# A change to a kernel

A Trainium2 kernel in raw Bass. Each change is traced through the code before it is run; then its result is given, and at the end why.

## The inputs

From the reference program:

~~~python
kernel_name = 'mk_adj_ffn_d4_adj_256_5ec9c3'
~~~

The reference program's inputs, by name, type and shape:

~~~text
x: float32 [1024, 256]
adj: int32 [1024, 1024]
L0_gnn_neigh: float32 [1024, 256]
L0_gnn_edge_emb: float32 [100000, 32]
L0_gnn_Wx1: float32 [256, 32]
L0_gnn_bx1: float32 [32]
L0_gnn_Wx2: float32 [32, 32]
L0_gnn_bx2: float32 [32]
L0_gnn_Wn1: float32 [256, 32]
L0_gnn_bn1: float32 [32]
L0_gnn_Wn2: float32 [32, 32]
L0_gnn_bn2: float32 [32]
L0_gnn_We: float32 [32, 32]
L0_gnn_be: float32 [32]
L0_gnn_Wv: float32 [256, 128]
L0_gnn_bv: float32 [128]
L0_gnn_Wfe: float32 [32, 128]
L0_gnn_bfe: float32 [128]
L0_gnn_Wfx: float32 [256, 128]
L0_gnn_bfx: float32 [128]
L0_ffn_gate_w: float32 [256, 16]
L0_ffn_gate_b: float32 [16]
L0_ffn_w1: float32 [16, 256, 512]
L0_ffn_b1: float32 [16, 512]
L0_ffn_w2: float32 [16, 512, 256]
L0_ffn_b2: float32 [16, 256]
L0_ffn_gamma: float32 [256]
L0_ffn_beta: float32 [256]
L1_gnn_W: float32 [256, 256]
L1_gnn_a_src: float32 [4, 64]
L1_gnn_a_dst: float32 [4, 64]
L1_ffn_gate_w: float32 [256, 8]
L1_ffn_gate_b: float32 [8]
L1_ffn_W1: float32 [8, 256, 512]
L1_ffn_b1: float32 [8, 512]
L1_ffn_W2: float32 [8, 512, 256]
L1_ffn_b2: float32 [8, 256]
L2_gnn_w1: float32 [256, 256]
L2_gnn_w2: float32 [256, 256]
L2_gnn_w3: float32 [256, 256]
L2_gnn_bias: float32 [256]
L2_ffn_Wr: float32 [256, 8]
L2_ffn_W1s: float32 [256, 1024]
L2_ffn_b1s: float32 [1024]
L2_ffn_W2s: float32 [1024, 256]
L2_ffn_b2s: float32 [256]
L2_ffn_W1p: float32 [8, 256, 1024]
L2_ffn_b1p: float32 [8, 1024]
L2_ffn_W2p: float32 [8, 1024, 256]
L2_ffn_b2p: float32 [8, 256]
L3_gnn_W: float32 [256, 256]
L3_gnn_a: float32 [512, 1]
L3_gnn_wtrans: float32 [512, 256]
L3_ffn_gate_w: float32 [256, 16]
L3_ffn_gate_b: float32 [16]
L3_ffn_w1: float32 [16, 256, 512]
L3_ffn_w2: float32 [16, 256, 512]
L3_ffn_w3: float32 [16, 512, 256]
~~~

## The kernel

This version passes the check below. Parts that the changes do not touch are left out, as marked.

~~~python
import concourse.bass as bass
from concourse import mybir
from contextlib import ExitStack
P = 128
N = 1024
NT = N // P
D = 256
DC = D // P
EPS = 1e-5
MASKED = -1e30
UN_NARROW, UN_WIDE = 4, 2
def build(nc, A, out, stop=99):
    F32, BF16, I32, U32 = mybir.dt.float32, mybir.dt.bfloat16, mybir.dt.int32, mybir.dt.uint32
    F32R = mybir.dt.float32r
    ALU, ACT, AX = mybir.AluOpType, mybir.ActivationFunctionType, mybir.AxisListType
    def max_tiles(experts):
        return (2 * N + experts * (P - 1)) // P
    def loop_tiles(experts, first, un):
        return -(-(first + max_tiles(experts)) // un) * un
    SLOTS = max(loop_tiles(16, 0, UN_NARROW), loop_tiles(8, NT, UN_WIDE)) * P
    xn_rows = nc.dram_tensor("xn_rows", [N, D], F32, kind="Internal").ap()
    OWN = 2 * N
    y_rows = nc.dram_tensor("y_rows", [OWN + SLOTS, D], F32, kind="Internal").ap()
    top = ExitStack()
    with top:
        def keep(name, shape, dt=F32):
            return top.enter_context(nc.sbuf_tensor(name, shape, dt))
        x = keep("x", [P, NT, D])
        xn = keep("xn", [P, NT, D + 1])
        xnT = keep("xnT", [P, DC, N])
        neg = keep("neg", [P, NT, N])
        ident = keep("ident", [P, P])
        ones_b = keep("ones_b", [P, P], BF16)
        before_b = keep("before_b", [P, P], BF16)
        iota_128 = keep("iota_128", [P, NT])
        iota_uns, lane_rows, turn_rows, part_rows = ({un: keep(f"{name}{un}", [P, 32]) for un in (UN_NARROW, UN_WIDE)}
                                                     for name in ("iota_un", "lane_row", "turn_row", "part_row"))
        before_e = keep("before_e", [P, 16, 16])
        stats = keep("stats", [P, NT, 6])
        mean_var = keep("mean_var", [P, NT, 2])
        rstd = keep("rstd", [P, NT, 1])
        power = keep("power", [P, NT, 1])
        wts = keep("wts", [P, 2, NT])
        etab = keep("etab", [1, 32], I32)
        more = keep("more", [1, 1], I32)
        table = keep("table", [P, 32 + UN_NARROW], U32)
        dest = keep("dest", [P, 32], U32)
        own = keep("own", [P, 32])
        iota_row = keep("iota_row", [P, P])
        iota_p = keep("iota_p", [P, 1])
        token_row, side_row = keep("token_row", [P, 2, NT]), keep("side_row", [P, 2, NT])
        lg = keep("lg", [P, NT, 16])
        v8 = keep("v8", [P, NT, 8])
        i8 = keep("i8", [P, NT, 8], U32)
        sems = []
        class Phase:
            def __init__(self, name):
                self.name, self.ctx = name, ExitStack()
            def __enter__(self):
                return self
            def sb(self, name, shape, dt=F32):
                return self.ctx.enter_context(nc.sbuf_tensor(f"{self.name}_{name}", shape, dt))
            def ps(self, name, shape, dt=F32):
                return self.ctx.enter_context(nc.psum_tensor(f"{self.name}_{name}", shape, dt))
            def sem(self, name):
                sems.append(nc.alloc_semaphore(f"{self.name}_{name}"))
                return sems[-1]
            def block(self):
                return self.ctx.enter_context(nc.Block(no_gpsimd_drain=True))
            def __exit__(self, *a):
                return self.ctx.__exit__(*a)
        def linker(eng, sem):
            count = [0]
            def link(ins):
                count[0] += 1
                ins.then_inc(sem, 1)
                eng.wait_ge(sem, count[0])
            return link
        def bc(ap, shape):
            return ap.to_broadcast(shape)
        def norm_gpsimd(pool, var_ready, rstd_ready):
            pool.wait_ge(var_ready, 1)
            nc.gpsimd.tensor_scalar(mean_var[:, :, 1:2], mean_var[:, :, 1:2], EPS, None, ALU.add)\
                .then_inc(rstd_ready, 1)
            pool.wait_ge(rstd_ready, 1)
            nc.gpsimd.tensor_tensor(rstd[:, :, :], mean_var[:, :, 1:2], power[:, :, :], ALU.pow)\
                .then_inc(rstd_ready, 1)
        def norm_vector(dve, link, var_ready, rstd_ready, xn_ready):
            for t in range(NT):
                ins = nc.vector.bn_stats(out=stats[:, t, :], in_=x[:, t, :])
            link(ins)
            for t in range(NT):
                ins = nc.vector.bn_aggr(out=mean_var[:, t, :], in_=stats[:, t, :])
            ins.then_inc(var_ready, 1)
            dve.wait_ge(rstd_ready, 2)
            for t in range(NT):
                nc.vector.tensor_scalar(xn[:, t, 0:D], x[:, t, :], mean_var[:, t, 0:1], rstd[:, t, :],
                                        ALU.subtract, ALU.mult).then_inc(xn_ready, 1)
        def rouse(ps, count):
            for n in range(count):
                nc.tensor.matmul(ps, ones_b[:, :], ones_b[:, :], start=True, stop=True)
        def norm_tensor(pe, tps, xn_ready, tp_ready, xnT_ready, idle=0):
            rouse(tps[1][:, 0, :], idle)
            for t in range(NT):
                pe.wait_ge(xn_ready, t + 1)
                if t >= 2:
                    pe.wait_ge(xnT_ready, t - 1)
                for c in range(DC):
                    ins = nc.tensor.transpose(tps[t % 2][:, c, :], xn[:, t, c * P:(c + 1) * P], ident[:, :])
                ins.then_inc(tp_ready, 1)
        def norm_scalar(act, tps, tp_ready, xnT_ready):
            for t in range(NT):
                act.wait_ge(tp_ready, t + 1)
                nc.scalar.activation(xnT[:, :, t * P:(t + 1) * P], tps[t % len(tps)][:, :, :], ACT.Copy)\
                    .then_inc(xnT_ready, 1)
        class Front:
# ... lines 117 to 141 left out
            def invert(self, pool, t):
# ... lines 143 to 145 left out
                pool.wait_ge(self.raised, t + 1)
                nc.gpsimd.tensor_tensor(rstd[:, t, :], mean_var[:, t, 1:2], power[:, t, :], ALU.pow)\
                    .then_inc(self.rstd_ready, 1)
            def norm(self, dve, t):
# ... lines 150 to 186 left out
        def constants(ph, neighT, neigh_loaded):
# ... lines 188 to 194 left out
            def _(sp):
                sp.dma_start(x[:, :, :], A["x"].rearrange("(t p) d -> p t d", p=P)).then_inc(loaded, 16)
                sp.dma_start(neighT[:, :, :], A["neighT"].rearrange("(c p) n -> p c n", p=P))\
                    .then_inc(neigh_loaded, 16)
                sp.wait_ge(loaded, 16)
            @block.gpsimd
            def _(pool):
                link = linker(pool, made)
                link(nc.gpsimd.memset(ident[:, :], 0.0))
                nc.gpsimd.affine_select(out=ident[:, :], in_=ident[:, :], compare_op=ALU.not_equal, fill=1.0,
                                        base=0, pattern=[[-1, P]], channel_multiplier=1)
                link(nc.gpsimd.memset(before_b[:, :], 1.0))
                nc.gpsimd.affine_select(out=before_b[:, :], in_=before_b[:, :], compare_op=ALU.is_gt, fill=0.0,
                                        base=0, pattern=[[1, P]], channel_multiplier=-1)
                nc.gpsimd.iota(iota_i[:, :], pattern=[[1, P]], base=0, channel_multiplier=0)
                link(nc.gpsimd.iota(iota_pi[:, :], pattern=[[1, 1]], base=0, channel_multiplier=1))
            @block.vector
            def _(dve):
                link = linker(dve, made_v)
                nc.vector.memset(ones_b[:, :], 1.0)
                nc.vector.memset(table[:, :], 0)
                nc.vector.memset(power[:, :, :], -0.5)
                nc.vector.memset(xn[:, :, D:D + 1], 1.0)
                dve.wait_ge(made, 3)
                nc.vector.tensor_copy(iota_p[:, :], iota_pi[:, :])
                for un in (UN_NARROW, UN_WIDE):
                    nc.vector.tensor_scalar(lane_i[un][:, :], iota_i[:, 0:32], un - 1, None, ALU.bitwise_and)
                    nc.vector.tensor_scalar(turn_i[un][:, :], iota_i[:, 0:32], un.bit_length() - 1, None,
                                            ALU.logical_shift_right)
                link(nc.vector.tensor_copy(iota_row[:, :], iota_i[:, :]))
                for k in range(2):
                    nc.vector.tensor_scalar(token_row[:, k, :], iota_row[:, 0:NT], float(P), None, ALU.mult)
                    nc.vector.memset(side_row[:, k, :], float((k + 1) * N))
                link(nc.vector.tensor_scalar(own[:, :], iota_row[:, 0:32], float(P), float(OWN), ALU.mult, ALU.add))
                nc.vector.tensor_scalar(own[:, :], own[:, :], iota_p[:, :], None, ALU.add)
                nc.vector.tensor_scalar(iota_128[:, :], iota_row[:, 0:NT], float(P), None, ALU.mult)
                for un in (UN_NARROW, UN_WIDE):
                    nc.vector.tensor_copy(lane_rows[un][:, :], lane_i[un][:, :])
                    nc.vector.tensor_copy(turn_rows[un][:, :], turn_i[un][:, :])
                    nc.vector.tensor_scalar(part_rows[un][:, :], iota_row[:, 0:32], 1.0 / un, None, ALU.mult)
                    nc.vector.tensor_scalar(iota_uns[un][:, :], iota_row[:, 0:32], float(un), None, ALU.mult)
                nc.vector.tensor_tensor(before_e[:, :, :], bc(iota_row[:, 0:16].unsqueeze(1), [P, 16, 16]),
                                        bc(iota_row[:, 0:16].unsqueeze(2), [P, 16, 16]), ALU.is_lt)
        def attention(block, ph, heads, slope, lowest, rows, rest, values, width, finish,
# ... lines 239 to 254 left out
            def _(sp):
                extra["sync"](sp)
# ... lines 257 to 295 left out
            def _(pool):
                link = linker(pool, pool_done)
                if "pool" in extra:
                    extra["pool"](pool)
                for u in range(units):
                    c = slice(u, u + 1)
                    pool.wait_ge(maxed, u + 1)
                    link(nc.gpsimd.tensor_scalar(bent[:, c], gm[:, c], -slope, rest[:, c], ALU.mult, ALU.add))
                    link(nc.gpsimd.tensor_scalar(b1[:, c], gm[:, c], -1.0, bent[:, c], ALU.mult,
                                                 ALU.max if lowest(u) else ALU.min))
                    nc.gpsimd.tensor_tensor(b2[:, c], b1[:, c], rest[:, c], ALU.subtract).then_inc(biased, 1)
                    if "pool_step" in extra:
                        extra["pool_step"](u, pool)
                if "pool_end" in extra:
                    extra["pool_end"](pool)
            @block.scalar
            def _(act):
                if "scalar" in extra:
                    extra["scalar"](act)
                def slope_of(u):
                    act.wait_ge(biased, u + 1)
                    if u >= 4:
                        act.wait_ge(shifted, u - 3)
                    nc.scalar.activation(t2[u % 4][:, :], g[u % 4][:, :], ACT.Identity, bias=b2[:, u:u + 1],
                                         scale=slope).then_inc(sloped, 1)
                def exp_of(u):
                    for hf in range(2):
                        act.wait_ge(turned, 2 * u + hf + 1)
                        if u >= 2 and hf == 0:
                            act.wait_ge(weighed, u - 1)
                        q = slice(hf * NT // 2, (hf + 1) * NT // 2)
                        nc.scalar.activation(pT[u % 2][:, q, :], tp[u % deep][:, q, :], ACT.Exp)\
                            .then_inc(exped, 1)
                ahead = 1
                slope_of(0)
                if "scalar_early" in extra:
                    slope_of(1)
                    extra["scalar_early"](act)
                    ahead = 2
                for u in range(ahead, units + 3):
                    if u >= 3:
                        exp_of(u - 3)
                    if u < units:
                        slope_of(u)
                    if "scalar_step" in extra:
                        extra["scalar_step"](u, act)
                if "scalar_end" in extra:
                    extra["scalar_end"](act)
# ... lines 344 to 381 left out
        def attend(block, ph, front, heads, slope, lowest, rows, rest, values, width, finish, scores, done, free=0,
                   settle=None, more=(), group=1):
            units = NT * heads
            def turn_at(t):
                return max(done(t) + 2, free)
            def place_at(t):
                return max(done(t) + 3, free + 1)
            def logits_at(t):
                return max(done(t) + 4, free + 2)
            def rank_at(t):
                return logits_at(t) + 1
# ... lines 393 to 447 left out
            def pool_step(u, pool):
                for t in range(NT):
                    if done(t) == u:
                        front.invert(pool, t)
# ... lines 452 to 455 left out
            def sync(sp):
                front.load(sp)
                front.store(sp)
# ... lines 459 to 465 left out
        def graph0(gate_of):
            HID, OUT, ED = 32, 128, 32
            with Phase("g0") as ph:
# ... lines 469 to 471 left out
                X_LO, N_LO = slice(HID, 2 * HID), slice(2 * HID, 3 * HID)
                V = ph.sb("V", [P, NT, OUT + 1])
                f01 = ph.sb("f01", [P, 2, OUT])
                with Phase("p0") as pp:
# ... lines 476 to 513 left out
                    ALL = 16 * len(loads)
                    @blk.sync
                    def _(sp):
                        for dst, src in loads:
                            sp.dma_start(dst, src).then_inc(loaded, 16)
                        for t in range(NT):
                            sp.dma_start(adj[:, t, :], A["adj"][t * P:(t + 1) * P, :]).then_inc(adj_loaded[t], 16)
                        for dst, src in again:
                            sp.dma_start(dst, src).then_inc(again_loaded, 16)
                        sp.wait_ge(loaded, ALL)
                        sp.wait_ge(neigh_loaded, 16)
                        sp.wait_ge(again_loaded, 16 * len(again))
# ... lines 526 to 569 left out
                    def _(pool):
                        norm_gpsimd(pool, var_ready, rstd_ready)
                    @blk.scalar
                    def _(act):
                        norm_scalar(act, tps, tp_ready, xnT_ready)
                        act.wait_ge(loaded, ALL)
                        for n, (t, ps) in enumerate(((tx, psA), (tn, psB))):
                            act.wait_ge(mm, n + 1)
                            nc.scalar.activation(t[:, :].rearrange("p (a b) -> p a b", a=2), ps[0:HID, :, :],
                                                 ACT.Tanh, bias=cols[0:HID, 2 * n:2 * n + 1]).then_inc(tanhed, 1)
                        act.wait_ge(again_loaded, 16 * len(again))
                        for n, (t, ps) in enumerate(((xa, psA), (na, psB))):
                            act.wait_ge(mm, 3 + n)
                            nc.scalar.activation(t[:, :].rearrange("p (a b) -> p a b", a=2), ps[0:3 * HID, :, :],
                                                 ACT.Identity, bias=cols[:, 2 * n + 1:2 * n + 2]).then_inc(rounded, 1)
                        act.wait_ge(mm, 5)
                        nc.scalar.activation(eatt[:, :], psA[0:2 * HID, 0, 0:2], ACT.Tanh, bias=cols[0:2 * HID, 4:5])\
                            .then_inc(tanhed, 1)
# ... lines 588 to 627 left out
                S = [ph.ps(f"S{n}", [P, 2, 512]) for n in range(2)]
                r = ph.sb("r", [P, NT])
                has = ph.sb("has", [P, NT])
# ... lines 631 to 650 left out
        def graph1(gate_of):
            H, DH, SLOPE = 4, 64, 0.2
            with Phase("g1") as ph:
                rest = ph.sb("rest", [P, NT, H])
                dst = ph.sb("dst", [P, H, N])
                V = ph.sb("V", [P, NT, H, DH + 1])
                with Phase("p1") as pp:
                    hT = pp.sb("hT", [P, DC, N])
                    w = pp.sb("w", [P, DC, D])
                    a_src = pp.sb("a_src", [P, DC, H])
                    a_dst = pp.sb("a_dst", [P, H, 1])
                    a_dstb = pp.sb("a_dstb", [P, H, P])
                    tps = [pp.ps(f"tps{n}", [P, DC, P]) for n in range(2)]
                    ps = [pp.ps(f"ps{n}", [P, 512]) for n in range(4)]
                    loaded, zeroed = pp.sem("loaded"), pp.sem("zeroed")
                    var_ready, rstd_ready = pp.sem("var_ready"), pp.sem("rstd_ready")
                    xn_ready, tp_ready, xnT_ready = pp.sem("xn"), pp.sem("tp"), pp.sem("xnT")
                    vd, mm, copied, spread = pp.sem("vd"), pp.sem("mm"), pp.sem("copied"), pp.sem("spread")
                    blk = pp.block()
                    ALL = 16 * (1 + 2 * H)
                    @blk.sync
                    def _(sp):
                        sp.dma_start(w[:, :, :], A["L1_gnn_WT"].rearrange("(c p) n -> p c n", p=P)).then_inc(loaded, 16)
                        sp.wait_ge(zeroed, 1)
                        for h in range(H):
                            part = slice(h % 2 * DH, (h % 2 + 1) * DH)
                            sp.dma_start(a_src[part, h // 2, h:h + 1], A["L1_gnn_a_src"][h, :].unsqueeze(1))\
                                .then_inc(loaded, 16)
                            sp.dma_start(a_dst[part, h, :], A["L1_gnn_a_dst"][h, :].unsqueeze(1)).then_inc(loaded, 16)
                        sp.wait_ge(loaded, ALL)
                    @blk.tensor
                    def _(pe):
                        norm_tensor(pe, tps, xn_ready, tp_ready, xnT_ready, 56)
                        pe.wait_ge(loaded, ALL)
                        pe.wait_ge(xnT_ready, NT)
                        n = 0
                        for fc in range(DC):
                            for hf in range(2):
                                for c in range(DC):
                                    ins = nc.tensor.matmul(ps[n % 4][:, :], w[:, c, fc * P:(fc + 1) * P],
                                                           xnT[:, c, hf * 512:(hf + 1) * 512],
                                                           start=(c == 0), stop=(c == DC - 1))
                                ins.then_inc(mm, 1)
                                n += 1
                        for t in range(NT):
                            pe.wait_ge(copied, n - 3)
                            for c in range(DC):
                                ins = nc.tensor.matmul(ps[n % 4][:, 0:D], xnT[:, c, t * P:(t + 1) * P], w[:, c, :],
                                                       start=(c == 0), stop=(c == DC - 1))
                            ins.then_inc(mm, 1)
                            n += 1
                        pe.wait_ge(spread, 1)
                        for h in range(H):
                            for hf in range(2):
                                pe.wait_ge(copied, n - 3)
                                nc.tensor.matmul(ps[n % 4][:, :], a_dstb[:, h, :], hT[:, h // 2, hf * 512:(hf + 1) * 512],
                                                 start=True, stop=True).then_inc(mm, 1)
                                n += 1
                        pe.wait_ge(copied, n - 3)
                        for t in range(NT):
                            for fc in range(DC):
                                ins = nc.tensor.matmul(ps[n % 4][:, t * H:(t + 1) * H], hT[:, fc, t * P:(t + 1) * P],
                                                       a_src[:, fc, :], start=(fc == 0), stop=(fc == DC - 1))
                        ins.then_inc(mm, 1)
                    @blk.gpsimd
                    def _(pool):
                        norm_gpsimd(pool, var_ready, rstd_ready)
                    @blk.scalar
                    def _(act):
                        norm_scalar(act, tps, tp_ready, xnT_ready)
                    @blk.vector
                    def _(dve):
                        link = linker(dve, vd)
                        nc.vector.memset(a_src[:, :, :], 0.0)
                        nc.vector.memset(a_dst[:, :, :], 0.0).then_inc(zeroed, 1)
                        norm_vector(dve, link, var_ready, rstd_ready, xn_ready)
                        nc.vector.memset(V[:, :, :, DH:DH + 1], 1.0)
                        dve.wait_ge(loaded, ALL)
                        nc.vector.tensor_copy(a_dstb[:, :, :], bc(a_dst[:, :, :], [P, H, P])).then_inc(spread, 1)
                        n = 0
                        for fc in range(DC):
                            for hf in range(2):
                                dve.wait_ge(mm, n + 1)
                                nc.vector.tensor_copy(hT[:, fc, hf * 512:(hf + 1) * 512], ps[n % 4][:, :])\
                                    .then_inc(copied, 1)
                                n += 1
                        for t in range(NT):
                            dve.wait_ge(mm, n + 1)
                            nc.vector.tensor_copy(V[:, t, :, 0:DH],
                                                  ps[n % 4][:, 0:D].rearrange("p (h d) -> p h d", h=H)).then_inc(copied, 1)
                            n += 1
                        for h in range(H):
                            for hf in range(2):
                                dve.wait_ge(mm, n + 1)
                                nc.vector.tensor_copy(dst[:, h, hf * 512:(hf + 1) * 512], ps[n % 4][:, :])\
                                    .then_inc(copied, 1)
                                n += 1
                        dve.wait_ge(mm, n + 1)
                        src = ps[n % 4][:, 0:NT * H].rearrange("p (t h) -> p t h", h=H)
                        nc.vector.tensor_scalar(rest[:, :, :], src, 1.0 - SLOPE, None, ALU.mult).then_inc(copied, 1)
                r, part = ph.sb("r", [P, NT, H, 1]), [ph.sb(f"part{n}", [P, H, DH]) for n in range(2)]
                tp = ph.ps("front_tp", [P, DC, P])
                psl = ph.ps("front_psl", [P, NT, gate_of[0]])
                front = Front(ph, *gate_of, [tp[:, :, :]], psl)
                block = ph.block()
                def finish(t, dve, link, o, gm):
                    link(nc.vector.reciprocal(r[:, t, :, :], o[:, :, DH:DH + 1]))
                    link(nc.vector.tensor_tensor(part[t % 2][:, :, :], o[:, :, 0:DH], bc(r[:, t, :, :], [P, H, DH]), ALU.mult))
                    return nc.vector.tensor_tensor(x[:, t, :], x[:, t, :], part[t % 2][:, :, :].rearrange("p h d -> p (h d)"),
                                                   ALU.add)
                attend(block, ph, front, H, SLOPE, lambda u: False, lambda u: dst[:, u % H, :],
                          rest[:, :, :].rearrange("p t h -> p (t h)"),
                          lambda u, c: V[:, c, u % H, :], DH + 1, finish, None, lambda t: (t + 1) * H + 3, group=H)
        def graph2(gate_of):
            KINDS = 3
            with Phase("g2") as ph:
                w = ph.sb("w", [P, DC, KINDS, D])
                high, low = (ph.sb(n, [P, NT, KINDS, D], F32R) for n in ("high", "low"))
                first12 = [ph.sb(f"first12{n}", [P, KINDS, D]) for n in range(2)]
                cut, rounded = ph.sem("cut"), ph.sem("rounded")
                bias = ph.sb("bias", [P, D])
                adjT = [ph.sb(f"adjT{n}", [P, NT, P], I32) for n in range(2)]
                mask = [ph.sb(f"mask{n}", [P, KINDS, NT, P], F32R) for n in range(2)]
                tps = [ph.ps(f"tps{n}", [P, DC, P]) for n in range(2)]
                psh = [ph.ps(f"psh{n}", [P, KINDS + 1, D]) for n in range(2)]
                pso = [ph.ps(f"pso{n}", [P, D]) for n in range(2)]
                loaded, vd, mm, split = ph.sem("loaded"), ph.sem("vd"), ph.sem("mm"), ph.sem("split")
                adjT_loaded = [ph.sem(f"adjT_loaded{n}") for n in range(2)]
                masked, summed, added = ph.sem("masked"), ph.sem("summed"), ph.sem("added")
                var_ready, rstd_ready = ph.sem("var_ready"), ph.sem("rstd_ready")
                xn_ready, tp_ready, xnT_ready = ph.sem("xn"), ph.sem("tp"), ph.sem("xnT")
                front = Front(ph, *gate_of, [q[:, :, :] for q in tps],
                              psh[0][:, 0, 0:NT * gate_of[0]].rearrange("p (t e) -> p t e", e=gate_of[0]))
# ... lines 784 to 786 left out
                def _(sp):
                    for v in range(KINDS):
                        sp.dma_start(w[:, :, v, :], A[f"L2_gnn_w{v + 1}"].rearrange("(c p) n -> p c n", p=P))\
                            .then_inc(loaded, 16)
                    sp.dma_start(bias[:, :], A["L2_gnn_bias"].unsqueeze(0).to_broadcast([P, D])).then_inc(loaded, 16)
                    for t in range(NT):
                        if t >= 2:
                            sp.wait_ge(masked, t - 1)
                        sp.dma_start(adjT[t % 2][:, :, :], adjT_v[:, :, t * P:(t + 1) * P])\
                            .then_inc(adjT_loaded[t % 2], 16)
                        if t == 1:
                            front.load(sp)
                    front.store(sp)
                @block.tensor
                def _(pe):
                    norm_tensor(pe, tps, xn_ready, tp_ready, xnT_ready, 56)
                    pe.wait_ge(loaded, 16 * (KINDS + 1))
                    for t in range(NT):
                        pe.wait_ge(xnT_ready, t + 1)
                        if t >= 2:
                            pe.wait_ge(split, t - 1)
                        for v in range(KINDS):
                            for c in range(DC):
                                ins = nc.tensor.matmul(psh[t % 2][:, v, :], xnT[:, c, t * P:(t + 1) * P],
                                                       w[:, c, v, :], start=(c == 0), stop=(c == DC - 1))
                        ins.then_inc(mm, 1)
                    pe.wait_ge(split, NT)
                    pe.wait_ge(rounded, NT)
                    for t in range(NT):
                        pe.wait_ge(masked, t + 1)
                        if t >= 2:
                            pe.wait_ge(added, t - 1)
                        for v in range(KINDS):
                            for c in range(NT):
                                for part in (high, low):
                                    ins = nc.tensor.matmul(
                                        pso[t % 2][:, :], mask[t % 2][:, v, c, :], part[:, c, v, :],
                                        start=(v == 0 and c == 0 and part is high),
                                        stop=(v == KINDS - 1 and c == NT - 1 and part is low))
                        ins.then_inc(summed, 1)
                        if t >= 2:
                            front.logits(pe, t - 2)
                        if t >= 1:
                            front.turn(pe, t - 1)
                    front.logits(pe, NT - 2)
                    front.turn(pe, NT - 1)
                    front.logits(pe, NT - 1)
                @block.gpsimd
                def _(pool):
                    norm_gpsimd(pool, var_ready, rstd_ready)
                    for t in range(NT):
                        front.invert(pool, t)
                @block.scalar
                def _(act):
                    norm_scalar(act, tps, tp_ready, xnT_ready)
                    for t in range(NT):
                        act.wait_ge(cut, t + 1)
                        nc.scalar.activation(high[:, t, :, :], first12[t % 2][:, :, :], ACT.Copy).then_inc(rounded, 1)
                    for t in range(NT):
                        front.place(act, t)
# ... lines 847 to 881 left out
                        dve.wait_ge(summed, t + 1)
                        nc.vector.tensor_tensor(x[:, t, :], x[:, t, :], pso[t % 2][:, :], ALU.add).then_inc(added, 1)
                        dve.wait_ge(added, t + 1)
                        front.moments(dve, t)
                    front.rank(dve, link, NT - 3)
                    front.norm(dve, NT - 1)
                    for t in range(NT - 2, NT):
                        front.rank(dve, link, t)
        def graph3(gate_of):
            SLOPE = 0.2
            with Phase("g3") as ph:
                rest = ph.sb("rest", [P, NT, 2])
                dst = ph.sb("dst", [P, 2, N])
                V = ph.sb("V", [P, NT, 2, D + 1])
                wt = ph.sb("wt", [P, DC, 2, D])
                wt_loaded = ph.sem("wt_loaded")
                with Phase("p3") as pp:
                    wT = pp.sb("wT", [P, DC, D])
                    a = pp.sb("a", [P, 2, DC])
                    wa = pp.sb("wa", [P, DC, 2])
                    wab = pp.sb("wab", [P, DC, P])
                    tps = [pp.ps(f"tps{n}", [P, DC, P]) for n in range(2)]
                    pd = [pp.ps(f"pd{n}", [P, 512]) for n in range(2)]
                    pw, pq = pp.ps("pw", [P, DC, 2]), pp.ps("pq", [P, NT])
                    loaded = pp.sem("loaded")
                    var_ready, rstd_ready = pp.sem("var_ready"), pp.sem("rstd_ready")
                    xn_ready, tp_ready, xnT_ready = pp.sem("xn"), pp.sem("tp"), pp.sem("xnT")
                    vd, folded, mm, spread = pp.sem("vd"), pp.sem("folded"), pp.sem("mm"), pp.sem("spread")
                    blk = pp.block()
                    @blk.sync
                    def _(sp):
                        sp.dma_start(wT[:, :, :], A["L3_gnn_WT"].rearrange("(f p) d -> p f d", p=P)).then_inc(loaded, 16)
                        sp.dma_start(a[:, :, :].rearrange("p k f -> p (k f)"), A["L3_gnn_aT"]).then_inc(loaded, 16)
                        for k in range(2):
                            sp.dma_start(wt[:, :, k, :], A["L3_gnn_wtrans"][k * D:(k + 1) * D, :]
                                         .rearrange("(c p) n -> p c n", p=P)).then_inc(wt_loaded, 16)
                        sp.wait_ge(loaded, 32)
                    @blk.tensor
                    def _(pe):
                        pe.wait_ge(loaded, 32)
                        for c in range(DC):
                            for f in range(DC):
                                ins = nc.tensor.matmul(pw[:, c, :], wT[:, f, c * P:(c + 1) * P], a[:, :, f],
                                                       start=(f == 0), stop=(f == DC - 1))
                        ins.then_inc(folded, 1)
                        norm_tensor(pe, tps, xn_ready, tp_ready, xnT_ready, 56)
                        pe.wait_ge(xnT_ready, NT)
                        pe.wait_ge(spread, 2)
                        for hf in range(2):
                            for c in range(DC):
                                ins = nc.tensor.matmul(pd[hf][:, :], wab[:, c, :], xnT[:, c, hf * 512:(hf + 1) * 512],
                                                       start=(c == 0), stop=(c == DC - 1))
                            ins.then_inc(mm, 1)
                        for t in range(NT):
                            for c in range(DC):
                                ins = nc.tensor.matmul(pq[:, t:t + 1], xnT[:, c, t * P:(t + 1) * P], wa[:, c, 0:1],
                                                       start=(c == 0), stop=(c == DC - 1))
                        ins.then_inc(mm, 1)
                    @blk.gpsimd
                    def _(pool):
                        norm_gpsimd(pool, var_ready, rstd_ready)
                    @blk.scalar
                    def _(act):
                        norm_scalar(act, tps, tp_ready, xnT_ready)
                    @blk.vector
                    def _(dve):
                        link = linker(dve, vd)
                        norm_vector(dve, link, var_ready, rstd_ready, xn_ready)
                        dve.wait_ge(folded, 1)
                        nc.vector.tensor_copy(wa[:, :, :], pw[:, :, :]).then_inc(spread, 1)
                        dve.wait_ge(spread, 1)
                        nc.vector.tensor_copy(wab[:, :, :], bc(wa[:, :, 1:2], [P, DC, P])).then_inc(spread, 1)
                        nc.vector.memset(V[:, :, 0, D:D + 1], 1.0)
                        nc.vector.memset(V[:, :, 1, D:D + 1], -1.0)
                        for hf in range(2):
                            dve.wait_ge(mm, hf + 1)
                            nc.vector.tensor_copy(dst[:, 0, hf * 512:(hf + 1) * 512], pd[hf][:, :])
                            nc.vector.tensor_scalar(dst[:, 1, hf * 512:(hf + 1) * 512], pd[hf][:, :], -1.0, None, ALU.mult)
                        dve.wait_ge(mm, 3)
                        for sign in range(2):
                            nc.vector.tensor_scalar(rest[:, :, sign], pq[:, :], (SLOPE - 1.0) if sign else (1.0 - SLOPE),
                                                    None, ALU.mult)
                r = ph.sb("r", [P, NT * 2])
                up, z, low, ex = (ph.sb(n, [P, 2, D]) for n in ("up", "z", "low", "ex"))
                pv = [ph.ps(f"pv{n}", [P, 2, D]) for n in range(2)]
                projected, placed = ph.sem("projected"), ph.sem("placed")
                low_ready, ex_ready, raised = ph.sem("low_ready"), ph.sem("ex_ready"), ph.sem("raised")
                front = Front(ph, *gate_of, [pv[0][:, 0, :].rearrange("p (c q) -> p c q", q=P)],
                              pv[1][:, 0, 0:NT * gate_of[0]].rearrange("p (t e) -> p t e", e=gate_of[0]))
                block = ph.block()
                def project(pe):
                    pe.wait_ge(wt_loaded, 32)
                    for t in range(NT):
                        if t >= 2:
                            pe.wait_ge(placed, t - 1)
                        for c in range(DC):
                            ins = nc.tensor.matmul(pv[t % 2][:, :, :], xnT[:, c, t * P:(t + 1) * P], wt[:, c, :, :],
                                                   start=(c == 0), stop=(c == DC - 1))
                        ins.then_inc(projected, 1)
                    pe.wait_ge(placed, NT)
                def place(act):
                    for t in range(NT):
                        act.wait_ge(projected, t + 1)
                        nc.scalar.activation(V[:, t, :, 0:D], pv[t % 2][:, :, :], ACT.Copy).then_inc(placed, 1)
                def finish(u, dve, link, o, gm):
                    t, sign = divmod(u, 2)
                    link(nc.vector.reciprocal(r[:, u:u + 1], o[:, 0, D:D + 1]))
                    if not sign:
                        return nc.vector.tensor_scalar(up[:, t % 2, :], o[:, 0, 0:D], r[:, u:u + 1], None, ALU.mult)
                    return nc.vector.scalar_tensor_tensor(out=z[:, t % 2, :], in0=o[:, 0, 0:D], scalar=r[:, u:u + 1],
                                                          in1=up[:, t % 2, :], op0=ALU.mult, op1=ALU.add)
                def lower(t, dve, link):
                    nc.vector.tensor_scalar(low[:, t % 2, :], z[:, t % 2, :], 0.0, None, ALU.min).then_inc(low_ready, 1)
                def elu(t, dve, link):
                    dve.wait_ge(ex_ready, t + 1)
                    link(nc.vector.scalar_tensor_tensor(out=z[:, t % 2, :], in0=z[:, t % 2, :], scalar=0.0,
                                                        in1=ex[:, t % 2, :], op0=ALU.max, op1=ALU.add))
                    nc.vector.scalar_tensor_tensor(out=x[:, t, :], in0=z[:, t % 2, :], scalar=-1.0, in1=x[:, t, :],
                                                   op0=ALU.add, op1=ALU.add).then_inc(raised, 1)
                def vector_step(u, dve, link, finished):
                    if u >= 5 and u % 2 == 1:
                        dve.wait_ge(finished, u - 3)
                        lower((u - 5) // 2, dve, link)
                    if u >= 7 and u % 2 == 1:
                        elu((u - 7) // 2, dve, link)
                def exp_step(t, act):
                    act.wait_ge(low_ready, t + 1)
                    nc.scalar.activation(ex[:, t % 2, :], low[:, t % 2, :], ACT.Exp).then_inc(ex_ready, 1)
                def scalar_step(u, act):
                    if u >= 6 and u % 2 == 0:
                        exp_step((u - 6) // 2, act)
                attend(block, ph, front, 2, SLOPE, lambda u: u % 2 == 1, lambda u: dst[:, u % 2, :],
                       rest[:, :, :].rearrange("p t h -> p (t h)"),
                       lambda u, c: V[:, c, u % 2, :], D + 1, finish, None, lambda t: 2 * t + 7,
                       settle=lambda dve, t: dve.wait_ge(raised, t + 1),
                       more={"tensor": project, "scalar_early": place, "scalar_step": scalar_step,
                             "scalar_end": lambda act: exp_step(NT - 1, act), "vector_step": vector_step,
                             "vector_end": lambda dve, link: elu(NT - 1, dve, link)})
        def gate(ph, L, E, all_probs, shared, un, function, spare, room):
            first = NT if shared else 0
            UN = un
            iota_un, lane_row, turn_row, part_row = iota_uns[UN], lane_rows[UN], turn_rows[UN], part_rows[UN]
            T = loop_tiles(E, first, UN)
            R = T - first
            ez = ph.sb("ez", [P, NT, E])
            oh = ph.sb("oh", [P, 2, NT, E])
            both = ph.sb("both", [P, NT, E], BF16)
            over = ph.sb("over", [P, E, NT])
            tiles = ph.sb("tiles", [P, E])
            prev = ph.sb("prev", [P, E, E])
            base = ph.sb("base", [P, E])
            upto = ph.sb("upto", [P, E])
            nth, start = ph.sb("nth", [P, 2, NT, E]), ph.sb("start", [P, 2, NT, E])
            pos = ph.sb("pos", [P, 2, NT], U32)
            posf = ph.sb("posf", [P, 2, NT])
            startf = ph.sb("startf", [P, 2, NT])
            slot_i, tile_i = ph.sb("slot_i", [P, 2 * NT], U32), ph.sb("tile_i", [P, 2 * NT], U32)
            slot_f = ph.sb("slot_f", [P, 2 * NT])
            POOL_SLOTS = 6
            tile_f = ph.sb("tile_f", [P, 2 * NT, 1])
            on_slot = ph.sb("on_slot", [P, 2 * NT, P], BF16)
            on_tile = ph.sb("on_tile", [P, 2 * NT, R])
            token = ph.sb("token", [P, 2 * NT, 3, R], BF16)
            side, row_f, none = (ph.sb(n, [P, R]) for n in ("side", "row_f", "none"))
            past = ph.sb("past", [1, R, E])
            et = ph.sb("et", [1, R])
            used = ph.sb("used", [P, R // UN])
            turns = ph.sb("turns", [P, 1])
            edges, above = ph.sb("edges", [P, UN - 1]), ph.sb("above", [P, 2 * NT, UN - 1])
            lane, back = ph.sb("lane", [P, 2 * NT, 1]), ph.sb("back", [P, 1])
            place, packed = ph.sb("place", [P, 2 * NT, 1]), ph.sb("packed", [1, R])
            den = ph.sb("den", [P, 3, NT])
            spent = ph.sb("spent", [P, 1])
            psr = room[0][:, 0:NT * E].rearrange("p (t e) -> p t e", e=E)
            psc = room[1][:, 0:E]
            pst = room[1][:, E:E + 3 * R].rearrange("p (k r) -> p k r", r=R)
            vd, mm, exped = ph.sem("vd"), ph.sem("mm"), ph.sem("exped")
            onehot, placed, centred = ph.sem("onehot"), ph.sem("placed"), ph.sem("centred")
            slots_known, on_slots = ph.sem("slots_known"), ph.sem("on_slots")
            on_tiles, weighted = ph.sem("on_tiles"), ph.sem("weighted")
            tiles_known, rows_known = ph.sem("tiles_known"), ph.sem("rows_known")
            def tensor_part(pe):
                pe.wait_ge(onehot, 1)
                for t in range(NT):
                    for q in range(t + 1):
                        nc.tensor.matmul(psr[:, t, :], (before_b if q == t else ones_b)[:, :], both[:, q, :],
                                         start=(q == 0), stop=(q == t))
                for q in range(NT):
                    ins = nc.tensor.matmul(psc[:, :], ones_b[:, :], both[:, q, :], start=(q == 0), stop=(q == NT - 1))
                ins.then_inc(mm, 1)
                pe.wait_ge(placed, 1)
                pe.wait_ge(weighted, 1)
                pe.wait_ge(on_slots, 1)
                for q in range(2 * NT):
                    ins = nc.tensor.matmul(pst[:, :, :], on_slot[:, q, :], token[:, q, :, :],
                                           start=(q == 0), stop=(q == 2 * NT - 1))
                ins.then_inc(mm, 1)
                rouse(spare, 72)
            def scalar_part(act):
                act.wait_ge(centred, 1)
                nc.scalar.activation(ez[:, :, :], ez[:, :, :], ACT.Exp)
                nc.scalar.activation(den[:, 0, :], den[:, 0, :], ACT.Exp).then_inc(exped, 1)
                act.wait_ge(on_tiles, 1)
                nc.scalar.activation(token[:, :, 1, :], on_tile[:, :, :], ACT.Copy, scale=iota_p[:, :]).then_inc(weighted, 1)
                nc.scalar.activation(spent[:, :], iota_p[:, :], function)
            def pool_part(pool):
                pool.wait_ge(slots_known, 1)
                for q in range(POOL_SLOTS):
                    ins = nc.gpsimd.tensor_scalar(on_slot[:, q, :], iota_row[:, :], slot_f[:, q:q + 1], None, ALU.is_equal)
                ins.then_inc(on_slots, 1)
            def vector_part(dve):
                link = linker(dve, vd)
                for k in range(2):
                    ins = nc.vector.tensor_tensor(oh[:, k, :, :], bc(iota_row[:, 0:E].unsqueeze(1), [P, NT, E]),
                                                  bc(i8[:, :, k:k + 1], [P, NT, E]), ALU.is_equal)
                link(ins)
                nc.vector.tensor_tensor(both[:, :, :], oh[:, 0, :, :], oh[:, 1, :, :], ALU.add).then_inc(onehot, 1)
                nc.vector.tensor_tensor(ez[:, :, :], lg[:, :, 0:E], bc(v8[:, :, 0:1], [P, NT, E]), ALU.subtract)
                nc.vector.tensor_tensor(den[:, 0, :], v8[:, :, 1], v8[:, :, 0], ALU.subtract).then_inc(centred, 1)
                if shared:
                    nc.vector.tensor_copy(dest[:, 0:first], own[:, 0:first])
                    nc.vector.memset(etab[0:1, 0:first], E)
                dve.wait_ge(mm, 1)
                for k in range(2):
                    ins = nc.vector.tensor_tensor(nth[:, k, :, :], oh[:, k, :, :], psr[:, :, :], ALU.mult)
                link(ins)
                link(nc.vector.tensor_reduce(posf[:, :, :], nth[:, :, :, :], AX.X, ALU.add))
                link(nc.vector.tensor_copy(pos[:, :, :], posf[:, :, :]))
                pairs = pos[:, :, :].rearrange("p k t -> p (k t)")
                link(nc.vector.tensor_scalar(slot_i[:, :], pairs, P - 1, None, ALU.bitwise_and))
                nc.vector.tensor_copy(slot_f[:, :], slot_i[:, :]).then_inc(slots_known, 1)
                nc.vector.tensor_scalar(tile_i[:, :], pairs, P.bit_length() - 1, None, ALU.logical_shift_right)
                link(nc.vector.tensor_tensor(over[:, :, :], bc(psc.unsqueeze(2), [P, E, NT]),
                                             bc(iota_128[:, :].unsqueeze(1), [P, E, NT]), ALU.is_gt))
                link(nc.vector.tensor_reduce(tiles[:, :], over[:, :, :], AX.X, ALU.add))
                link(nc.vector.tensor_tensor(prev[:, :, :], bc(tiles[:, :].unsqueeze(1), [P, E, E]),
                                             before_e[:, 0:E, 0:E], ALU.mult))
                link(nc.vector.tensor_reduce(base[:, :], prev[:, :, :], AX.X, ALU.add))
                nc.vector.tensor_tensor(upto[:, :], base[:, :], tiles[:, :], ALU.add)
                for k in range(2):
                    ins = nc.vector.tensor_tensor(start[:, k, :, :], oh[:, k, :, :], bc(base[:, :].unsqueeze(1), [P, NT, E]),
                                                  ALU.mult)
                link(ins)
                nc.vector.tensor_scalar(used[:, :], iota_un[:, 0:R // UN], upto[:, E - 1:E], None, ALU.is_lt)
                link(nc.vector.tensor_reduce(startf[:, :, :], start[:, :, :, :], AX.X, ALU.add))
                nc.vector.tensor_tensor(tile_f[:, :, 0], startf[:, :, :].rearrange("p k t -> p (k t)"), tile_i[:, :], ALU.add)
                link(nc.vector.tensor_reduce(turns[:, :], used[:, :], AX.X, ALU.add))
                nc.vector.tensor_scalar(back[:, :], turns[:, :], -1.0, 1.0 / UN, ALU.mult, ALU.add)
                link(nc.vector.tensor_scalar(edges[:, :], iota_row[:, 1:UN], turns[:, :], None, ALU.mult))
                link(nc.vector.tensor_tensor(above[:, :, :], bc(tile_f[:, :, :], [P, 2 * NT, UN - 1]),
                                             bc(edges[:, :].unsqueeze(1), [P, 2 * NT, UN - 1]), ALU.is_ge))
                link(nc.vector.tensor_reduce(lane[:, :, 0], above[:, :, :], AX.X, ALU.add))
                link(nc.vector.scalar_tensor_tensor(out=place[:, :, 0], in0=lane[:, :, 0], scalar=back[:, :],
                                                    in1=tile_f[:, :, 0], op0=ALU.mult, op1=ALU.add))
                nc.vector.tensor_tensor(on_tile[:, :, :], bc(part_row[:, 0:R].unsqueeze(1), [P, 2 * NT, R]),
                                        bc(place[:, :, :], [P, 2 * NT, R]), ALU.is_equal).then_inc(on_tiles, 1)
                dve.wait_ge(on_tiles, 1)
                for row, n in ((token_row, 0), (side_row, 2)):
                    nc.vector.tensor_tensor(token[:, :, n, :], on_tile[:, :, :],
                                                  bc(row[:, :, :].rearrange("p k t -> p (k t)").unsqueeze(2), [P, 2 * NT, R]),
                                                  ALU.mult)
                nc.vector.tensor_tensor(on_slot[:, POOL_SLOTS:, :], bc(iota_row[:, :].unsqueeze(1), [P, 2 * NT - POOL_SLOTS, P]),
                                        bc(slot_f[:, POOL_SLOTS:].unsqueeze(2), [P, 2 * NT - POOL_SLOTS, P]), ALU.is_equal)\
                    .then_inc(placed, 1)
                link(nc.vector.scalar_tensor_tensor(out=packed[:, :], in0=lane_row[0:1, 0:R], scalar=turns[0:1, :],
                                                    in1=turn_row[0:1, 0:R], op0=ALU.mult, op1=ALU.add))
                link(nc.vector.tensor_tensor(past[:, :, :], bc(upto[0:1, :].unsqueeze(1), [1, R, E]),
                                             bc(packed[:, :].unsqueeze(2), [1, R, E]), ALU.is_le))
# ... lines 1150 to 1172 left out
        def combine(ph, shared, post_norm, final, room):
            K = 3 if shared else 2
# ... lines 1175 to 1197 left out
            def rstds(pool):
                if post_norm:
                    norm_gpsimd(pool, var_ready, rstd_ready)
# ... lines 1201 to 1235 left out
        def experts(L, E, F, kind, all_probs, shared, w1_name, w2_name, b2_name, post_norm, final):
            first = NT if shared else 0
            UN = un = UN_WIDE if shared else UN_NARROW
            T = loop_tiles(E, first, UN)
            EN = E + shared
            FC = F // P
            up = 2 if kind == "silu" else 1
            function = {"relu": ACT.Relu, "gelu": ACT.Gelu, "silu": ACT.Silu}[kind]
            W1C = up * DC * F + (0 if kind == "silu" else FC)
            LEAST = (first + 2 * N // P) // UN
            HEAD = max(2, first // UN)
            LAG = UN + (2 if shared else 1)
            with Phase(f"r{L}") as pr, Phase(f"e{L}") as ph:
# ... lines 1249 to 1252 left out
                gate_tensor, gate_scalar, gate_vector, gate_pool, gate_dest, tiles_known, rows_known = \
                    gate(pr, L, E, all_probs, shared, un, function, pY[1][:, 0:P], room)
                w1 = [ph.sb(f"w1{n}", [P, W1C]) for n in range(UN)]
                w2 = [ph.sb(f"w2{n}", [P, FC * D]) for n in range(UN)]
# ... lines 1257 to 1291 left out
                def before(i, b, by):
                    return i + (b - by) // UN, (b - by) % UN
                def early(i, b, n):
                    return isinstance(i, int) and UN * i + b < n
                @block.sync
                def _(sp):
                    def guess(b):
                        return E if shared else b * E // UN
# ... lines 1300 to 1425 left out
                def _(act):
                    def step(i, b):
                        t = UN * i + b
                        act.wait_ge(w2_loaded[b], 16 * (i + 2))
                        if not early(i, b, 2):
                            act.wait_ge(y_summed, t - 1)
                        nc.scalar.activation(w2_hi[b % 2][:, :], w2[b][:, :], ACT.Copy).then_inc(w2_rounded, 1)
                        act.wait_ge(h_summed, t + 1)
                        if kind == "silu":
                            if not early(i, b, 2):
                                act.wait_ge(h_ready, t - 1)
                            nc.scalar.activation(sg[b % 2][:, :, :], pH[b % 2][:, 0:FC, :], function)\
                                .then_inc(h_gated, 1)
                        else:
                            if not early(i, b, 2):
                                act.wait_ge(h_split, t - 1)
                            for f in range(FC):
                                b1 = w1[b][:, DC * F + f:DC * F + f + 1]
                                ins = nc.scalar.activation(hT[b % 2][:, f, :], pH[b % 2][:, f, :],
                                                           function, bias=b1)
                            ins.then_inc(h_ready, 1)
                        act.wait_ge(h_ready, t + 1)
                        nc.scalar.activation(h_hi[b % 2][:, :, :], hT[b % 2], ACT.Copy).then_inc(h_rounded, 1)
                    gate_scalar(act)
                    loop(act, step)
# ... lines 1451 to 1460 left out
                    def next_rows(b, r):
                        nc.vector.tensor_copy(idx[b][:, :], table[:, bass.ds(r, 1)]).then_inc(idx_ready, 1)
# ... lines 1463 to 1517 left out
                def _(sp):
                    sp.dma_start(out.rearrange("(t p) d -> p t d", p=P), x[:, :, :]).then_inc(stored, 16)
                    sp.wait_ge(stored, 16)
        def ffn(L, E, F, kind, b2=True, all_probs=False, shared=0, post_norm=False, final=False):
            experts(L, E, F, kind, all_probs, shared, f"w1_{L}", f"w2_{L}", f"b2_{L}" if b2 else None,
                    post_norm, final)
# ... lines 1524 to 1541 left out
    def a(n):
        return np.asarray(inputs[n])
    def rows(w):
        e, k, f = w.shape
        return w.reshape(e, k // P, P, f).transpose(0, 2, 1, 3).reshape(e, P, k // P * f)
    def cols(b):
        return b.reshape(b.shape[0], -1, P).transpose(0, 2, 1)
# ... lines 1549 to 1568 left out
STOP = 99
def kernel(**inputs):
# ... lines 1571 to 1575 left out
    A = {n: nc.dram_tensor(n + "_in", v.shape, mybir.dt.from_np(v.dtype), kind="ExternalInput").ap()
         for n, v in arrays.items()}
    out = nc.dram_tensor("out", [N, D], mybir.dt.float32, kind="ExternalOutput").ap()
# ... lines 1579 to 1582 left out
~~~

## The check

Each version is built for the chip and then run in the instruction-level simulator with its race detector on. The run must end, and the outputs must be finite and agree with the reference within bounds. A version can fail by a data race, a semaphore race, a deadlock, NaN or inf, wrong values, a read of memory that it has not written, or a refusal by the build. The simulator fills memory that was never written with NaN and refuses most reads of bytes that still belong to an earlier tile. The race detector takes semaphore waits and drains, with what follows from them, as order. Queue order serves between TensorE's matmuls and transposes, except in the row-tile case below; on another engine it does not order a compute instruction's write after an earlier compute instruction's read, whatever the distance. It also counts as data races, when nothing orders them, two engines on one PSUM bank and 32-partition quadrant, reads included; two matmuls from different row tiles of one tiling mode into one bank and quadrant; and two Pool instructions in which different Q7 cores both read or both write the same 16 partitions, the cores being counted from each operand's start partition. A wait on an engine's compute instruction covers its earlier compute instructions. Most reads of SBUF or PSUM bytes last written under another tensor's name are refused, padding included.

## Change 1, to the kernel above

~~~diff
--- before.py
+++ after.py
@@ -47,7 +47,7 @@
         dest = keep("dest", [P, 32], U32)
         own = keep("own", [P, 32])
         iota_row = keep("iota_row", [P, P])
-        iota_p = keep("iota_p", [P, 1])
+        iota_p, spent = keep("iota_p", [P, 1]), keep("spent", [P, 1])
         token_row, side_row = keep("token_row", [P, 2, NT]), keep("side_row", [P, 2, NT])
         lg = keep("lg", [P, NT, 16])
         v8 = keep("v8", [P, NT, 8])
@@ -717,6 +717,7 @@
                         norm_gpsimd(pool, var_ready, rstd_ready)
                     @blk.scalar
                     def _(act):
+                        nc.scalar.activation(spent[:, :], iota_p[:, :], ACT.Exp)
                         norm_scalar(act, tps, tp_ready, xnT_ready)
                     @blk.vector
                     def _(dve):
@@ -942,6 +943,7 @@
                         norm_gpsimd(pool, var_ready, rstd_ready)
                     @blk.scalar
                     def _(act):
+                        nc.scalar.activation(spent[:, :], iota_p[:, :], ACT.Exp)
                         norm_scalar(act, tps, tp_ready, xnT_ready)
                     @blk.vector
                     def _(dve):
@@ -1051,7 +1053,6 @@
             lane, back = ph.sb("lane", [P, 2 * NT, 1]), ph.sb("back", [P, 1])
             place, packed = ph.sb("place", [P, 2 * NT, 1]), ph.sb("packed", [1, R])
             den = ph.sb("den", [P, 3, NT])
-            spent = ph.sb("spent", [P, 1])
             psr = room[0][:, 0:NT * E].rearrange("p (t e) -> p t e", e=E)
             psc = room[1][:, 0:E]
             pst = room[1][:, E:E + 3 * R].rearrange("p (k r) -> p k r", r=R)
~~~

### Trace

1. The hunks in order.
 - Hunk 1 adds `spent = keep("spent", [P, 1])`, a float32 SBUF tensor of 4 bytes per partition, alive for the whole kernel.
 - Hunk 2 adds `nc.scalar.activation(spent[:, :], iota_p[:, :], ACT.Exp)` at the head of the p1 scalar block, with no wait and no increment.
 - Hunk 3 adds the same line at the head of the p3 scalar block.
 - Hunk 4 removes `spent = ph.sb("spent", [P, 1])` from `gate`, so the name in `scalar_part` now resolves to the outer tensor.

2. Scope of the name. `scalar_part` has `nc.scalar.activation(spent[:, :], iota_p[:, :], function)`. `gate`, `graph1` and `graph3` are nested in `build`, and `spent` is assigned before any of them is called. None of the printed lines assigns `spent` locally after the removal, so the closure resolves. `iota_p` was already read through the same closure.

3. Space. The outer tensor adds 4 bytes per partition, perhaps padded, for the whole kernel; the gate loses the same amount. In the gate phases the sum is unchanged. In the other phases growth is one small tensor. The total cannot be formed from the printed lines, and the growth is tiny.

4. Operand legality. Input [P,1] float32 in SBUF, output [P,1] float32 in SBUF, function Exp, no pointer bias. ScalarE reads and writes SBUF. This is the form already used in `scalar_part`, with another function.

5. Is `iota_p` written before the p1 read? `constants` writes it with `nc.vector.tensor_copy(iota_p[:, :], iota_pi[:, :])` after `dve.wait_ge(made, 3)`. The write is followed by `link(nc.vector.tensor_copy(iota_row[:, :], iota_i[:, :]))`, whose wait covers earlier Vector instructions. Graph1 follows an earlier layer's expert phase, whose `scalar_part` also reads `iota_p` as `scale=iota_p[:, :]`. That read is behind `on_tiles`, raised by Vector long after the linked copy. So ScalarE has already been ordered after the write. No later printed line writes `iota_p`.

6. Is Exp of the values finite? `iota_pi` comes from `pattern=[[1, 1]], base=0, channel_multiplier=1`, so partition p holds p: 0 to 127. exp(127) is about 1.4e55, while float32 ends at 3.4e38, which is exp(88.7). Partitions 89 to 127 therefore get +inf in `spent`. The earlier use ran `function`, one of Relu, Gelu or Silu, and those of 127 give 127 at most. So the passing code never produced an inf there; the new line does, in 39 partitions.

7. Does that inf matter? `spent` is read by no printed line, so no output carries it. The check, however, says outputs must be finite, and lists NaN or inf as a failure. The question is whether an inf in a scratch tensor is itself a failure. The statement "the outputs must be finite" attaches to outputs; the failure list says "NaN or inf" without that restriction. A simulator that inspects each instruction's result would stop at the first Exp, in p1. Elsewhere, the masked values use -1e30 rather than -inf, which fits a kernel kept finite throughout, but that does not prove an intermediate check.

8. Write after write on `spent`. Writers are the gates' `scalar_part` and the two new lines, all on ScalarE. The Trainium skill's page on ScalarE's neighbours in PSUM says ScalarE queues are strict FIFO, yet a same-engine completion order needs more under this check. Is a wait present between two writers? Between a gate's write and the p1 write lie the `act.wait_ge(h_ready, t + 1)` waits of `step`: ScalarE waits on its own later `h_ready` increments when `kind` is not silu, or on Vector products that follow its `h_gated` output for silu. A wait on an engine's compute instruction covers its earlier compute instructions, so the gate's write is done. Between p1 and the next gate, ScalarE waits on `tp_ready` and on `biased`, and `attend` follows with the `sloped` and `exped` chains feeding back through `turned` and `weighed`; these finish after later ScalarE instructions. The block ends also separate phases.

9. Neighbours. In p1 the next instruction is `act.wait_ge(tp_ready, 1)` in `norm_scalar`; the counts of `xnT_ready` are unaffected since the new line increments nothing. In p3 likewise. No semaphore changes, no PSUM touched.

10. Weighing. Naming, space, legality, initialisation and order all close. The one concrete abnormality is certain on every schedule: Exp over 0 to 127 overflows float32 from partition 89. It reaches no output, but it is an inf "on the way". The forecast is that the run stops at p1's added activation on a non-finite result, with a pass the alternative if only outputs are examined.

Verdict before the run: it produces NaN or inf (chance of passing: 30 in 100).

### Result

The version produced NaN or inf.

~~~text
NonfiniteError: dt.float32@iota_p_set:[[1, 128], [1, 1]]_acted has 39 nonfinite elements, 30.46875%
~~~

## Trying a fix

Steps 6 and 7 found this fault. The message's 39 nonfinite elements are partitions 89 to 127 of 128, or 30.46875%, of the Exp of `iota_p`. The repair tried here bounds the exponent; the same line in p3 needs a repair too.

~~~diff
--- before.py
+++ after.py
@@ -718,5 +718,5 @@
                     @blk.scalar
                     def _(act):
-                        nc.scalar.activation(spent[:, :], iota_p[:, :], ACT.Exp)
+                        nc.scalar.activation(spent[:, :], iota_p[:, :], ACT.Exp, scale=1.0 / P)
                         norm_scalar(act, tps, tp_ready, xnT_ready)
                     @blk.vector
@@ -944,5 +944,5 @@
                     @blk.scalar
                     def _(act):
-                        nc.scalar.activation(spent[:, :], iota_p[:, :], ACT.Exp)
+                        nc.scalar.activation(spent[:, :], iota_p[:, :], ACT.Exp, scale=1.0 / P)
                         norm_scalar(act, tps, tp_ready, xnT_ready)
                     @blk.vector
~~~

With `scale=1.0 / P` the exponent runs from 0 to 127/128, so every result lies between 1 and e. Exp still runs first in both scalar blocks, and no semaphore count or space total changes. The remaining risk is an ordering fault on the shared `spent`, or on `iota_p`, that the stop in the first run hid. The waits between its writers make that unlikely. Chance of passing: 90 in 100.

The patched version passed the check.

The run confirms that the scaled operand removes the non-finite result and that no second fault was hidden behind it in the check; the patched version was not run on a chip. The patch cures the overflow at its source and adds no wait. It gives up no part of the change: Exp is still the first activation of both scalar blocks. The p3 hunk was not tested without the p1 hunk, so neither is proven alone. The printed lines show no further place to mend.

## Why change 1 failed

The deciding rule comes from the check's "NaN or inf", as the run applied it: an inf in an activation's result fails even where no output uses it.

Before the change `scalar_part` read the same `iota_p`, but with `function` being Relu, Gelu or Silu, whose results stay finite on those values.

On a chip the overflow would only leave a bad value in `spent`, which no printed line reads; only the checker objects. This was not run on a chip.

The trace in hindsight. Step 6 decided it, and its count holds. Step 7 left open whether an inf in an unread scratch tensor fails the check; the result settles that it does where an activation produces it.

Step 5 (graph1 after an earlier expert phase) and step 8 (the silu `h_ready` path, and the order across phases) rested partly on left-out lines. The pass of the patched version, which keeps the same reads of `iota_p` and writers of `spent`, agrees with both. The trace named no second fault, and none appeared.

To carry over. When a dummy activation is added on a borrowed operand, work out that operand's values and the new function's range over them: under this check, Exp of a partition index overflows float32 from 89 up and fails even if nothing reads the result.
